# A change to a kernel

A Trainium2 kernel in Tile. Each change is traced through the code before it is run; then its result is given, and at the end why.

## The inputs

The reference program's inputs, by name, type and shape:

~~~text
x: float32 [64, 32, 512]
itok_B_0_15: int32 [64]
itok_B_6_15: int32 [64]
itok_Bx16_0_63: int32 [64, 16]
itok_B_207_1644: int32 [64]
L0_cond_weights: float32 [16, 32, 32]
L1_cond_base_weight: float32 [512, 512]
L1_cond_base_bias: float32 [512]
L1_cond_lora_A_w: float32 [32, 16, 512]
L1_cond_lora_B_w: float32 [32, 512, 16]
L2_cond_Wq: float32 [4096, 512]
L2_cond_Wk: float32 [1024, 512]
L2_cond_Wv: float32 [1024, 512]
L2_cond_Wo: float32 [512, 4096]
L2_cond_q_norm_w: float32 [128]
L2_cond_k_norm_w: float32 [128]
L2_cond_k_cache: float32 [64, 32, 8, 128]
L2_cond_v_cache: float32 [64, 32, 8, 128]
L3_cond_weights: float32 [16, 32, 32]
~~~

## The kernel

This version passes the check below. Parts that the changes do not touch are left out, as marked.

~~~python
import math
from contextlib import ExitStack
import numpy as np
import concourse.bass as bass
import concourse.tile as tile
from concourse import mybir
from concourse._compat import with_exitstack
from concourse.masks import make_identity
F32 = mybir.dt.float32
I32 = mybir.dt.int32
AF = mybir.ActivationFunctionType
ALU = mybir.AluOpType
AX = mybir.AxisListType
PSUM = bass.MemoryType.PSUM
DRAM = bass.MemoryType.DRAM
# ... lines 16 to 23 left out
P = 128
B, S, HID = 64, 32, 512
NT = B * S // P
NB = P // S
NC = HID // P
D = 128
HK, REP = 8, 4
NPAIR = HK // 2
NG = 2
KG = HK // NG
L = 512
LA = L + S
PAGES, PSIZE = 64, 32
NPP = L // PSIZE
# ... lines 38 to 43 left out
CUT = 9 * PSIZE
# ... lines 45 to 71 left out
):
# ... lines 73 to 82 left out
    const = ctx.enter_context(tc.tile_pool(name="const", bufs=1))
    dram = ctx.enter_context(tc.tile_pool(name="dram", bufs=1, space=DRAM))
    wpool = ctx.enter_context(tc.tile_pool(name="weights", bufs=1))
    small = ctx.enter_context(tc.tile_pool(name="small", bufs=4))
# ... lines 87 to 89 left out
    ident = const.tile([P, P], F32, name="ident")
    make_identity(nc, ident)
    def same_batch(pool):
        same = pool.tile([P, P], F32, name="same")
        nc.gpsimd.memset(same, 0.0)
        for j in range(NB):
            nc.gpsimd.memset(same[j * S : (j + 1) * S, j * S : (j + 1) * S], 1.0)
        return same
    lane = const.tile([P, 1], I32, name="lane")
    nc.gpsimd.iota(lane, pattern=[[0, 1]], base=0, channel_multiplier=1)
# ... lines 100 to 105 left out
    lane32_f, lane16_f = lanes("lane32", S), lanes("lane16", RANK)
    def rows_of(pool, name, source, n, size, lanes, times=1.0, first=0.0, tag=None):
        i = pool.tile([P, n], I32, name=name, tag=tag or name)
        for c in range(0, n, 64):
# ... lines 110 to 114 left out
            nc.vector.tensor_scalar(i[:, c : c + m], f[:, :m], times, first, ALU.mult, ALU.add)
        return i
    cond_rows = rows_of(
        const, "cond_rows", ints_sb[:, I_COND : I_COND + NT], NT, S, lane32_f
# ... lines 119 to 123 left out
    def channel_diagonal(pool, same, table, t):
        rows = pool.tile([P, S], F32, name="mix_rows", bufs=2)
        gather(rows, table, cond_rows[:, t : t + 1])
        diag = pool.tile([P, NB, S], F32, name="mix_diag", bufs=4)
        nc.vector.tensor_tensor(
            diag,
            rows.unsqueeze(1).to_broadcast([P, NB, S]),
            same.rearrange("p (j c) -> p j c", j=NB),
            ALU.mult,
        )
        return diag
    w_sb = {}
    def load_kv_weights(g, kind, i, queue=nc.sync):
        if i == 0:
            w_sb[kind] = wpool.tile(
                [P, NC, KG * D], F32, name=f"w{'kv'[kind]}{g}", tag=f"w{kind}"
            )
        queue.dma_start(
# ... lines 142 to 144 left out
    def load_q_weights(g, k, i, queue=nc.sync):
        if i == 0:
            w_sb["q", k] = wpool.tile([P, NC, REP * D], F32, name=f"wq{g}_{k}", tag=f"w{2 + k}")
        part = slice(i * NC // 2, (i + 1) * NC // 2)
        queue.dma_start(out=w_sb["q", k][:, part], in_=wq[KG * g + k][:, part])
    def load_o_weights(k, i, queue=nc.sync):
        if i == 0:
            tag = f"w{(1, 0, 2, 3, 4, 5, 6, 7)[k]}"
            w_sb["o", k] = wpool.tile([P, REP, HID], F32, name=f"wo{k}", tag=tag)
        part = slice(i * REP // 2, (i + 1) * REP // 2)
        queue.dma_start(out=w_sb["o", k][:, part], in_=wo[k][:, part])
    x_dram = [dram.tile([P, HID], F32, name=f"x_{t}") for t in range(NT)]
    xT_dram = [dram.tile([P, NC, P], F32, name=f"xT_{t}") for t in range(NT)]
    xS_dram = [dram.tile([P, 2, NC, P], F32, name=f"xS_{p}") for p in range(NT // 2)]
    rot_dram = [dram.tile([P, 2, 2, D], F32, name=f"rot_{t}") for t in range(NT)]
    kT_dram = [dram.tile([PAGES, D, KG * PSIZE], F32, name=f"kT_{g}") for g in range(NG)]
    v_dram = [dram.tile([PAGES * PSIZE, KG * D], F32, name=f"v_{g}") for g in range(NG)]
    vn_dram = [
# ... lines 163 to 169 stand in the diff
        [dram.tile([P, KG * REP, P], F32, name=f"o_{g}_{t}") for t in range(NT)] for g in range(NG)
    ]
    with ExitStack() as l2:
        proj = ExitStack()
        proj_pool = proj.enter_context(tc.tile_pool(name="proj", bufs=1, side="right"))
        first = ExitStack()
        first_pool = first.enter_context(tc.tile_pool(name="first", bufs=1, side="right"))
        start = ExitStack()
        start_pool = start.enter_context(tc.tile_pool(name="start", bufs=1, side="right"))
        ps_s = l2.enter_context(tc.tile_pool(name="ps_s", bufs=1, space=PSUM))
        ps_t = l2.enter_context(tc.tile_pool(name="ps_t", bufs=1, space=PSUM))
        ps_m = l2.enter_context(tc.tile_pool(name="ps_m", bufs=1, space=PSUM))
        ps_a = first.enter_context(tc.tile_pool(name="ps_a", bufs=1, space=PSUM))
        room = {}
        LAG = 2
        VLAG = LAG + 1
        SLOTS = NB * KG
        steps = [(g, t) for g in range(NG) for t in range(NT)]
        units = [(s, j) for s in range(len(steps)) for j in range(NB)]
        lo, hi = slice(0, NC // 2), slice(NC // 2, NC)
        class Turn:
            def __init__(self, g, c, pool, bufs):
                self.g, self.c, self.pool, self.bufs = g, c, pool, bufs
                self.first = 2 * g * PAGES * PSIZE + c * P
                self.rows = pool.tile([P, 2, 2 * D], F32, name="page_rows", bufs=bufs)
                nc.sync.dma_start(out=self.rows, in_=self.cached(0))
            def cached(self, what):
                return bass.AP(
                    tensor=kv_cache.tensor,
                    offset=kv_cache.offset + self.first * 4 * D + what * 2 * D,
                    ap=[[4 * D, P], [PAGES * PSIZE * 4 * D, 2], [1, 2 * D]],
                )
            def turn(self):
                if self.g:
                    self.ps = ps_t.tile([P, HID], F32, name="pageT_ps", tag="t")
                else:
                    self.ps = ps_s.tile([P, 2 * HID], F32, name="s_ps")
                for k in range(KG):
                    nc.tensor.transpose(
                        self.ps[:, k * P : (k + 1) * P],
                        self.rows[:, k // 2, (k % 2) * D : (k % 2 + 1) * D],
                        ident,
                    )
            def keep(self):
                self.turned = self.rows.rearrange("d i f -> d (i f)").rearrange(
                    "d (p k s) -> d p k s", p=4, k=KG
                )
                nc.scalar.copy(
                    self.turned, self.ps[:, :HID].rearrange("d (k p s) -> d p k s", k=KG, p=4)
                )
            def store(self):
# ... lines 221 to 225 left out
                nc.sync.dma_start(
                    out=kT_dram[self.g][4 * c : 4 * c + 4].rearrange("p d f -> d p f"),
                    in_=self.turned.rearrange("d p k s -> d p (k s)"),
                )
        norm_w = {}
        def angles():
# ... lines 232 to 240 left out
            pos = start_pool.tile([P, NT], F32, name="pos")
            nc.vector.tensor_scalar(
                pos, ints_sb[:, I_POS : I_POS + NT], 1.0, lane32_f, ALU.mult, ALU.add
            )
            n = NT * D // 2
            trig = w_sb["trig"] = wpool.tile([P, 2, NT, D // 2], F32, name="trig", tag="w8")
            first_two = wpool.tile([P, 2, NT, D // 2], F32, name="angles", tag="w6")
# ... lines 248 to 252 left out
            nc.vector.tensor_tensor(
                angle,
                pos.unsqueeze(2).to_broadcast([P, NT, D // 2]),
                freq.unsqueeze(1).to_broadcast([P, NT, D // 2]),
# ... lines 257 to 284 left out
            for name, scale in (("q", -SCALE * ROOT), ("k", ROOT)):
                raw = raw_of[name]
                for what in ("cos", "sin"):
                    norm_w[name, what] = start_pool.tile(
                        [P, 2, D // 2], F32, name=f"{name}_{what}"
# ... lines 290 to 294 left out
        def rotary(t):
            if t < 2:
                step = pair_of[0].steps[t]
                step.rot = {kind: rotary_tile(pair_of[0], kind, t) for kind in "qk"}
# ... lines 299 to 301 left out
            for kind in "qk":
                for i, what in enumerate(("cos", "sin")):
                    nc.vector.tensor_tensor(
                        (step.rot if t < 2 else rot_of[t])[kind][:, i, :].rearrange(
# ... lines 306 to 317 left out
        def store_rotary(t):
            rot = pair_of[0].steps[t].rot if t < 2 else rot_of.pop(t)
            for i, kind in enumerate("qk"):
                nc.sync.dma_start(out=rot_dram[t][:, i], in_=rot[kind])
        class First:
            def __init__(self, t):
                self.t = t
            def load(self):
                t = self.t
                self.x = first_pool.tile([P, HID], F32, name="x_sb", bufs=4)
                nc.sync.dma_start(out=self.x, in_=x[t * P : (t + 1) * P, :])
            def fetch(self):
                self.rows = first_pool.tile([P, S], F32, name="mix_rows", bufs=2)
                gather(self.rows, w0, cond_rows[:, self.t : self.t + 1])
                if self.t:
                    self.fetch_b()
            def fetch_b(self):
                if self.t % 2 == 0:
                    at = slice(self.t // 2, self.t // 2 + 1)
                    lora["b"] = first_pool.tile([P, HID], F32, name="b_rows", bufs=2)
                    gather(lora["b"], lora_b, lora["rows"][:, at])
                self.b_rows = lora["b"]
            def fetch_a(self):
# ... lines 341 to 346 stand in the diff
                    self.rows.unsqueeze(1).to_broadcast([P, NB, S]),
# ... lines 348 to 366 stand in the diff
                    nc.tensor.transpose(
                        self.ps_of_turn[:, c, :], src[:, c * P : (c + 1) * P], ident
                    )
            def turn_a(self):
                self.turn(lora["a"], "aT", "to")
                self.ps_of_a = self.ps_of_turn
            def keep_a(self):
# ... lines 374 to 381 stand in the diff
            def ranks(self):
                self.h = ps_a.tile([P, P], F32, name="h_ps", tag="tx")
                for c in range(NC):
                    nc.tensor.matmul(
                        self.h,
                        lhsT=lora["aT"][:, c, :],
                        rhs=self.xT[:, c, :],
                        start=(c == 0),
                        stop=(c == NC - 1),
                    )
            def own_ranks(self):
                self.hT = first_pool.tile([P, P], F32, name="hT", bufs=2)
                nc.vector.tensor_tensor(self.hT, self.h, lora["mask"][self.t % 2], ALU.mult)
            def linear(self, chunks):
                if chunks[0] == 0:
                    self.ps = ps_a.tile([P, HID], F32, name="l1_ps", tag="l")
                for c in chunks:
                    nc.tensor.matmul(
                        self.ps,
                        lhsT=self.xT[:, c, :] if c < NC else self.hT,
                        rhs=lora["base"][:, c, :] if c < NC else self.b_rows,
                        start=(c == 0),
                        stop=(c == NC),
                    )
            def turn_out(self):
                self.turn(self.x, "x2T", "to")
            def keep_out(self):
                p, i = divmod(self.t, 2)
                pool = first_pool if p or i else proj_pool
                name = "ab"[i]
                self.x2T = pool.tile([P, NC, P], F32, name=f"x_{name}")
                nc.scalar.copy(self.x2T, self.ps_of_turn)
                if (p, i) == (0, 0):
                    pair_of[0].x[name] = self.x2T
            def sums(self):
                p = self.t // 2
                pool = first_pool if p else proj_pool
                a, b = first_of[self.t - 1].x2T, self.x2T
                s = pool.tile([P, NC, P], F32, name="x_12")
                nc.vector.tensor_tensor(s[:, lo], b[:, lo], b[:, hi], ALU.add)
                nc.vector.tensor_tensor(s[:, hi], s[:, lo], a[:, lo], ALU.subtract)
                r = pool.tile([P, NC, P], F32, name="x_34")
# ... lines 424 to 426 left out
                if p == 0:
                    pair_of[0].x["12"], pair_of[0].x["34"] = s, r
            def queue(self):
                return nc.sync if self.t < NT - 3 else nc.gpsimd
            def store_x(self):
                self.queue().dma_start(out=x_dram[self.t], in_=self.x)
            def store(self):
                self.queue().dma_start(out=xT_dram[self.t], in_=self.x2T)
            def store_sums(self):
                for i in (0, 1):
# ... lines 437 to 442 stand in the diff
                mask_i, pattern=[[-RANK, NB], [0, S]], base=-i * P // 2, channel_multiplier=1
            )
            low = first_pool.tile([P, P], F32, name="mask_low", tag="mix_diag", bufs=2)
            mask = first_pool.tile([P, P], F32, name=f"lora_mask{i}")
            nc.vector.tensor_scalar(low, mask_i, 0.0, None, ALU.is_ge)
            nc.vector.tensor_scalar(mask, mask_i, float(RANK), None, ALU.is_lt)
            nc.vector.tensor_tensor(mask, mask, low, ALU.mult)
            return mask
        class Step:
            def __init__(self, s):
                self.g, self.t = steps[s]
                self.rot = {}
        class Pair:
            def __init__(self, i):
                self.g, p = divmod(i, NT // 2)
                self.first = p == 0
                self.last = p == NT // 2 - 1
                self.p = p
                self.x = {}
                self.steps = []
                for j in (0, 1):
                    s = step_of[2 * i + j] = Step(2 * i + j)
                    self.steps.append(s)
            def load(self, name):
# ... lines 467 to 472 left out
                n = NC // 2 if name == "b" else NC
                self.x[name] = proj_pool.tile([P, n, P], F32, name=f"x_{name}2" if name == "b" else f"x_{name}")
                nc.sync.dma_start(out=self.x[name], in_=src)
            def load_rotary(self, kind):
                for i, step in enumerate(self.steps):
                    step.rot[kind] = rotary_tile(self, kind, i)
                    nc.sync.dma_start(
                        out=step.rot[kind], in_=rot_dram[step.t][:, "qk".index(kind)]
                    )
        KV = "kv"
        def block_sum(b, what):
# ... lines 484 to 487 left out
            if what != 3 and w_sb[key, what] is None:
                shape = [P, NC // 2, REP * D] if b == KV else [P, 2, NC // 2, REP * D]
# ... lines 490 to 507 left out
        class Block:
# ... lines 509 to 517 left out
            def __init__(self, pair, b, slots):
                self.pair, self.b, self.slots = pair_of[pair], b, slots
            def project(self, i, c):
                x, half, w = self.ORDER[i]
                if c == 0 and i % 2 and self.slots[2 * i] in range(front + 22, -2):
                    self.ps = ps_s.tile([P, 2 * HID], F32, name="s_ps")[:, :HID]
                elif c == 0:
                    self.ps = ps_m.tile([P, HID], F32, name="proj_ps", tag="m")
                nc.tensor.matmul(
                    self.ps,
# ... lines 528 to 538 left out
            def take(self, i):
# ... lines 540 to 543 left out
                elif i == 1:
                    self.early = self.late if self.b == KV else self.new()
# ... lines 546 to 548 left out
                elif i == 3:
                    if self.b == KV:
                        self.early = self.new()
                    self.v = (self.early if self.b == KV else self.late)[:, 1]
# ... lines 553 to 560 left out
            def store_values(self, i):
                step = self.pair.steps[i]
                nc.sync.dma_start(
                    out=vn_dram[step.g][step.t], in_=self.late[:, i].rearrange("p h d -> p (h d)")
                )
        class Norm:
            def __init__(self, block, i):
                self.block, self.i = block, i
                self.ss = small.tile([P, 2, REP], F32, name="ss")
            def squares(self, half):
                block = self.block
                self.raw = block.late if self.i == 1 else block.early
                sq = proj_pool.tile([P, D], F32, name="sq")
                for h in range(REP):
# ... lines 575 to 577 left out
            def power(self):
                nc.gpsimd.tensor_scalar(self.ss, self.ss, D * EPS, None, ALU.add)
                self.rstd = small.tile([P, 2 * REP], F32, name="rstd")
                nc.gpsimd.tensor_tensor(
                    self.rstd,
                    self.ss.rearrange("p i h -> p (i h)"),
                    minus_half.to_broadcast([P, 2 * REP]),
                    ALU.pow,
                )
            def scale(self):
                raw = self.raw.rearrange("p i h d -> p (i h) d")
                nc.vector.tensor_tensor(
                    raw, raw, self.rstd.unsqueeze(2).to_broadcast([P, 2 * REP, D]), ALU.mult
                )
            def turns(self, what, d):
                if self.i == KV:
                    rot = self.block.pair.rot_k[:, :, what, d]
                    return rot.unsqueeze(2).to_broadcast([P, 2, REP, d.stop - d.start])
                rot = self.block.pair.steps[self.i].rot["q"][:, what, d]
                return rot.unsqueeze(1).to_broadcast([P, 2 * REP, d.stop - d.start])
            def heads(self, x):
                return x if self.i == KV else x.rearrange("p i h d -> p (i h) d")
            def straight(self):
                self.a = proj_pool.tile([P, 2, REP, D], F32, name="rot_a", bufs=2)
                nc.vector.tensor_tensor(
                    self.heads(self.a), self.heads(self.raw), self.turns(0, slice(0, D)), ALU.mult
                )
            def swapped(self):
                self.b = proj_pool.tile([P, 2, REP, D], F32, name="rot_b")
                half = D // 2
                for i in (0, 1):
                    dst, src = [slice(j * half, (j + 1) * half) for j in (i, 1 - i)]
                    nc.vector.tensor_tensor(
                        self.heads(self.b)[..., dst],
                        self.heads(self.raw)[..., src],
# ... lines 613 to 618 left out
            def turn(self):
                self.turned = self.raw.rearrange("p i h d -> p (i h d)").rearrange(
                    "p (c m s) -> p c m s", c=NC, s=S
                )
                nc.vector.transpose(
                    self.turned, self.a.rearrange("p i h (c e) -> p c (i h) e", c=NC)
                )
            def store(self):
                pair = self.block.pair
                for i in (0, 1) if self.i == KV else (self.i,):
                    step = pair.steps[i]
                    if self.i == KV:
# ... lines 631 to 645 stand in the diff
                self.s, self.j = units[u]
                g, t = steps[self.s]
                self.g, self.t = g, t
                b = t * NB + self.j
                self.kT = room["kT"].tile([P, NPP + 1 + KG, KG, PSIZE], F32, name="kT")
                at = b * NC
                for i in range(NPP // NC):
                    _, page = nc.values_load_multi_w_load_instructions(
                        table[i * S : i * S + 1, at : at + NC],
                        engines=[SP],
                        min_val=0,
# ... lines 657 to 659 left out
                    for c in range(NC):
                        nc.sync.dma_start(
                            out=self.kT[:, c * (NPP // NC) + i].rearrange("p k s -> p (k s)"),
# ... lines 663 to 665 left out
            def fetch_values(self):
                at = slice(self.b * NC + len(self.v), self.b * NC + len(self.v) + 1)
                v = room["v"].tile([P, KG * D], F32, name="v_sb", bufs=8)
                gather(v, v_dram[self.g][:, :], v_rows[:, at])
                self.v.append(v)
            def mask(self):
                self.pen = room["attn"].tile([P, LA], F32, name="pen")
                nc.gpsimd.tensor_scalar(
                    self.pen, key_f, seq_f[:, self.b : self.b + 1], BIG, ALU.is_ge, ALU.mult
                )
            def fetch_new(self):
                self.v_new = room["v"].tile([P, D], F32, name="v_new", bufs=NB)
                nc.sync.dma_start(
                    out=self.v_new,
                    in_=vn_dram[self.g][self.t][self.j * S : (self.j + 1) * S, :].rearrange(
                        "s (k d) -> k s d", k=KG
# ... lines 682 to 690 stand in the diff
                self.sm, self.total, self.pT = {}, {}, {}
            def scores(self, k):
                q = self.kT[:, NPP + 1 + k].rearrange("p h s -> p (h s)")
                ps = ps_s.tile([P, 2 * HID], F32, name="s_ps")
                last_scores[:] = [ps]
                first, n1 = HID - CUT, CUT // PSIZE
                nc.tensor.matmul(
                    ps[:, first:HID], lhsT=q, rhs=self.kT[:, :n1, k, :], start=True, stop=True
                )
                nc.tensor.matmul(
                    ps[:, HID : first + LA], lhsT=q, rhs=self.kT[:, n1 : NPP + 1, k, :], start=True, stop=True
                )
                sm = self.sm[k] = room["attn"].tile([P, LA], F32, name="sm", bufs=3)
                top = small.tile([P, 1], F32, name="top")
                nc.vector.tensor_tensor_reduce(
                    out=sm,
                    in0=ps[:, first : first + LA],
# ... lines 708 to 715 left out
                nc.scalar.activation(sm, sm, AF.Exp, bias=top, scale=-1.0, accum_out=total)
# ... lines 717 to 722 left out
            def flip_new(self):
                if last_scores:
                    ps = last_scores.pop()[:, :P]
                else:
                    ps = ps_s.tile([P, 2 * HID], F32, name="s_ps")[:, :P]
                nc.tensor.transpose(ps, self.new.rearrange("p k s -> p (k s)"), ident)
                self.pT_new = room["attn"].tile([P, P], F32, name="pT_new", bufs=NB)
                nc.scalar.copy(self.pT_new, ps)
            def flip(self, k):
                ps = ps_t.tile([P, NC, P], F32, name="pT_ps", tag="t")
                for c in range(NC):
                    nc.tensor.transpose(ps[:, c, :], self.sm[k][:, c * P : (c + 1) * P], ident)
                pT = self.pT[k] = room["attn"].tile([P, NC, P], F32, name="pT")
                nc.vector.tensor_copy(pT, ps)
            def values(self, k, chunks):
                if self.j == 0 and chunks[0] == 0:
                    o_of[self.s, k] = room["o"].tile([P, NB, P], F32, name="o_ps", tag=f"o{k}")
# ... lines 740 to 748 left out
            def values_new(self):
                for k in range(KG):
                    rows_k = slice(k * S, (k + 1) * S)
                    nc.tensor.matmul(
                        o_of[self.s, k][:, self.j, :],
                        lhsT=self.v_new[rows_k, :],
                        rhs=self.pT_new[rows_k, :],
                        start=False,
                        stop=(self.j == NB - 1),
                        skip_group_check=True,
                    )
        def finish(s, k, copy):
            o_ps = o_of.pop((s, k))
            if s == len(steps) - 1 and k == KG - 1:
# ... lines 763 to 769 stand in the diff
                o_ps.rearrange("p j (h s) -> p h j s", h=REP),
# ... lines 771 to 778 stand in the diff
        def at(slot, where, do, *args):
            plan.setdefault((slot, where), []).append((do, args))
        def run(slot, where):
            for do, args in plan.pop((slot, where), ()):
                do(*args)
        step_of, pair_of, unit_of, turn_of, first_of = {}, {}, {}, {}, {}
        o_of, oT_of, rot_of = {}, {}, {}
        pieces = []
        busy = {}
        ROOM = 2.0
        COST = {"scale": 1.2, "straight": 1.2, "swapped": 1.3, "turn": 1.2}
        NEXT = {"scale": "straight", "straight": "swapped", "swapped": "turn"}
        def norm_piece(slot):
            for piece in pieces:
                ready, norm, name = piece
                if ready <= slot and busy.get(slot, 0) + COST[name] <= ROOM:
                    break
            else:
                return
            busy[slot] = busy.get(slot, 0) + COST[name]
            getattr(norm, name)()
# ... lines 800 to 806 stand in the diff
                at(slot + 1, "take", norm.sum)
            pieces[at_piece] = (slot + 2 * later, norm, NEXT[name])
        def begin_norm(slot, norm):
            at(slot + 1, "power", norm.power)
            pieces.append((slot + 2, norm, "scale"))
        def begin_block(pair, b, slots):
            block = Block(pair, b, slots)
            norms = [Norm(block, KV)] if b == KV else [Norm(block, 0), Norm(block, 1)]
            for i in range(7):
                for c in (0, 1):
                    at(slots[2 * i + c], "pe", block.project, i, c)
                last = slots[2 * i + 1]
                at(last, "act" if i == 0 else "take" if last < 0 else "dve", block.take, i)
                if b == KV:
                    squares = {4: (0, 0), 5: (0, 1)}.get(i)
                    if i in (1, 6):
                        at(last, "store", block.store_values, i // 5)
                else:
                    squares = {1: (0, 0), 4: (0, 1), 5: (1, 1), 6: (1, 0)}.get(i)
                if squares:
                    norm = norms[squares[0]]
                    at(last, "act", norm.squares, squares[1])
                    if i == (5 if b == KV else (4, 6)[squares[0]]):
                        at(last, "pe", begin_norm, last, norm)
                busy[last] = busy.get(last, 0) + 0.7 * (0, 1, 1, 1, 1, 2, 1)[i]
        def call(table, key, name, *args):
            getattr(table[key], name)(*args)
# ... lines 834 to 846 stand in the diff
                        at(home + w, "store", make, pair_of, i + 1, Pair, i + 1)
                    at(home + w, "store", call, pair_of, i + 1, "load", name)
            if i == 0:
                at(home + 4, "store", call, pair_of, 0, "load", "b")
            if i:
                at(home + 2, "fetch", call, pair_of, i, "load_rotary", "k")
                at(home + 9, "fetch", call, pair_of, i, "load_rotary", "q")
            for b, slots in (
                (KV, (0, 0, 1, 2, 3, 3, 4, 5, 6, 6, 7, 8, 9, 9)),
                (0, (10, 11, 12, 12, 13, 14, 15, 15, 16, 17, 18, 18, 19, 20)),
                (1, (21, 21, 22, 23, 24, 24, 25, 26, 27, 27, 28, 29, 30, 30)),
            ):
                slots = [home + w for w in slots]
                at(slots[0], "fetch", begin_block, i, b, slots)
# ... lines 861 to 876 left out
            if p == NT // 2 - 1:
                if g == NG - 1:
                    loads = [(load_o_weights, k) for k in range(2 * KG)]
                else:
                    loads = [(load_kv_weights, g + 1, k) for k in (1, 0)]
                    loads += [(load_q_weights, g + 1, k) for k in range(KG)]
                if g == NG - 1:
                    places = (
                        (7, 8), (11, 12), (16, 18), (20, 21), (23, 25), (36, 38), (27, 29), (24, 26)
                    )
                else:
                    places = ((3, 4), (9, 10), (14, 15), (21, 22), (25, 26), (32, 33))
                for slots, load in zip(places, loads):
                    for j, w in enumerate(slots):
# ... lines 891 to 897 stand in the diff
            f = [first_of, t]
            at(home - 5 if t > 1 else begin, "fetch", make, *f, First, t)
            at(home - 4 if t > 1 else begin, "fetch", call, *f, "load")
            at(max(begin, home - 4) if t > 1 else begin, "pool", call, *f, "fetch")
            if t % 2 == 0:
# ... lines 903 to 911 stand in the diff
                turned.reverse()
                products.reverse()
# ... lines 914 to 920 stand in the diff
            at(home + 2, "pe", call, *f, "linear", (3, 4))
            at(home + 2, "power", call, *f, "add")
            at(home + 3, "store", call, *f, "store_x")
            at(home + 3, "turn", call, *f, "turn_out")
            at(home + 3, "keep", call, *f, "keep_out")
            at(home + 4, "store", call, *f, "store")
# ... lines 927 to 944 stand in the diff
            home = front + 6 + max(c - 1, 0) * 10 // NT
# ... lines 946 to 957 stand in the diff
        def early_tile(name):
            pool, tag = (wpool, "w8") if name == "a11" else (o_pools[0], "a11" if name == "s3" else name)
            early[name] = pool.tile([P, KG * REP, P], F32, name="o_in", tag=tag)
        def fetch_o(name, i):
            if i == 0:
                early_tile(name)
            part = slice(i * KG * REP // 2, (i + 1) * KG * REP // 2)
            g, t = int(name[2]) - 1, int(name[1]) - 1
            nc.gpsimd.dma_start(out=early[name][:, part], in_=o_dram[g][t][:, part])
        def early_sum(dst, a, b, op, i):
            if dst not in early:
                early_tile(dst)
            part = slice(i * KG * REP // 2, (i + 1) * KG * REP // 2)
            dst, a, b = [early[name][:, part] for name in (dst, a, b)]
# ... lines 972 to 975 left out
        def early_product(name, operand, group, half, i):
# ... lines 977 to 979 left out
            nc.tensor.matmul(
                early[name][:, : HID // 2],
                lhsT=early[operand][:, i, :],
                rhs=w_sb["o", group * KG + i // REP][:, i % REP, columns],
                start=(i == 0),
                stop=(i == KG * REP - 1),
            )
        def early_keep(name):
            ps = early[name]
            tag = {"p1": "w9", "p2": "w10", "p7": "w11"}[name]
            early[name] = wpool.tile([P, HID // 2], F32, name=name, tag=tag)
            nc.scalar.copy(early[name], ps[:, : HID // 2])
        home = n - 33
# ... lines 993 to 997 left out
        ):
            for i, w in enumerate(slots):
                at(home + w, "store", fetch_o, name, i)
# ... lines 1001 to 1004 left out
        ):
            for i in range(KG * REP):
                at(home + begins + i * over // (KG * REP), "pe", early_product, *what, i)
# ... lines 1008 to 1018 left out
        def slot(i):
            run(i, "fetch")
            run(i, "pool")
            new, k = None, i % KG
            if 0 <= i < n:
                new = unit_of[i // KG]
                new.scores(k)
            old = unit_of[(i - VLAG) // KG] if i >= VLAG else None
            if old:
                old.values((i - VLAG) % KG, (0, 1))
            turned = unit_of[(i - LAG) // KG] if LAG <= i < n + LAG else None
            if turned:
                turned.flip((i - LAG) % KG)
            if old:
                old.values((i - VLAG) % KG, (2, 3))
            if turned and (i - LAG) % KG == KG - 1:
                turned.flip_new()
            if new:
                new.divide(k)
            if old and (i - VLAG) % SLOTS == SLOTS - 1:
                for u in range(old.u - NB + 1, old.u + 1):
                    unit_of[u].values_new()
                for c in range(KG):
                    last = old.s == len(steps) - 1
# ... lines 1043 to 1045 left out
                    at(behind + 1, "store", store, old.s, c)
# ... lines 1047 to 1049 left out
            run(i, "late")
            run(i, "power")
            norm_piece(i)
            run(i, "turn")
            if i >= 0:
                run(i, "dve")
            norm_piece(i)
            norm_piece(i)
            run(i, "dve")
            run(i, "keep")
            run(i, "act")
# ... lines 1061 to 1066 stand in the diff
                    out=adapt_sb[i * P // 2 : (i + 1) * P // 2, :],
                    in_=bass.AP(
                        tensor=ints.tensor,
                        offset=ints.offset + I_ADAPT + i,
                        ap=[[2 * N_INT, P // 2], [2, NT // 2]],
                    ),
# ... lines 1073 to 1098 stand in the diff
                    nc.vector.tensor_copy(key_f, key_i)
                    nc.vector.memset(key_f[:, L:], -BIG)
                    v_rows = rows_of(const, "v_rows", table, B * NC, PSIZE, lane32_f)
# ... lines 1102 to 1108 stand in the diff
                    room["pages"] = pages.enter_context(
                        tc.tile_pool(name="pages", bufs=1, side="right")
                    )
                    room["v"] = l2.enter_context(tc.tile_pool(name="v", bufs=2))
                    room["attn"] = l2.enter_context(tc.tile_pool(name="attn", bufs=2))
                    room["o"] = l2.enter_context(tc.tile_pool(name="ps_o", bufs=1, space=PSUM))
                if i == SLOTS * NT + 8:
                    pages.close()
                if i == n - 27:
                    assert not pieces
                    proj.close()
                    o_pools.append(
                        ctx.enter_context(tc.tile_pool(name="o_first", bufs=1, side="right"))
                    )
                slot(i)
            run(n + VLAG, "store")
        assert not plan and not pieces, plan
        assert next(more, "end") == "end"
    with ExitStack() as l3:
        sums = l3.enter_context(tc.tile_pool(name="sums", bufs=1))
        pool = l3.enter_context(tc.tile_pool(name="out", bufs=1))
        psum = l3.enter_context(tc.tile_pool(name="out_ps", bufs=2, space=PSUM))
        HALF = HID // 2
        def block(g, half):
            cols = slice(half * HALF, (half + 1) * HALF)
            return [w_sb["o", KG * g + k][:, :, cols] for k in range(KG)]
        def new_block(name):
            w = sums.tile([P, KG, REP, HALF], F32, name=name)
# ... lines 1137 to 1140 left out
        def product(o, w):
            ps = psum.tile([P, HID], F32, name="out_ps", tag="p", bufs=6)
            for i in range(KG * REP):
                nc.tensor.matmul(
                    ps[:, :HALF],
                    lhsT=o[:, i, :],
                    rhs=w[i // REP][:, i % REP, :],
                    start=(i == 0),
                    stop=(i == KG * REP - 1),
                )
            return ps[:, :HALF]
        def add(dst, a, b):
            nc.vector.tensor_tensor(dst, a, b, ALU.add)
        w11, w_3, w21, w22 = block(0, 0), block(0, 1), block(1, 0), block(1, 1)
        lo, hi = slice(0, HALF), slice(HALF, HID)
        def mixed(t, x3, diag):
            ps = psum.tile([P, HID], F32, name="mix_ps")
            nc.tensor.matmul(
                ps, lhsT=diag.rearrange("p j c -> p (j c)"), rhs=x3, start=True, stop=True
            )
            y = pool.tile([P, HID], F32, name="y", bufs=2)
            add(y, ps, x3)
            nc.sync.dma_start(out=out[t * P : (t + 1) * P, :], in_=y)
        same = same_batch(pool)
        with tc.manual_schedule(engines=ENGINES):
            waiting = []
            for pair in range(NT // 2):
                t = 2 * pair
                names = ("a11", "a12", "a21", "a22")
                if pair:
                    a11, a12, a21, a22 = [
                        (pool if pair % 2 and name < "a2" else o_pools[0]).tile(
                            [P, KG * REP, P], F32, name="o_in", tag=name
# ... lines 1174 to 1180 left out
                x3 = [pool.tile([P, HID], F32, name="x3", bufs=4) for _ in (0, 1)]
                for i in (0, 1):
                    nc.sync.dma_start(out=x3[i], in_=x_dram[t + i])
                if pair:
# ... lines 1185 to 1187 left out
                    s3 = wpool.tile([P, KG * REP, P], F32, name="s3", tag="w8")
# ... lines 1189 to 1220 left out
                diag = [channel_diagonal(pool, same, w3, t + i) for i in (0, 1)]
                p_4 = product(a22, w_4)
                add(x3[1][:, lo], p_4, x3[1][:, lo])
                waiting = [(t + i, x3[i], diag[i]) for i in (0, 1)]
# ... lines 1225 to 1246 left out
):
# ... lines 1248 to 1250 left out
        return np.repeat(np.asarray(v).reshape(NT, NB).T, S, axis=0)
# ... lines 1252 to 1294 left out
    args.append(nc.dram_tensor("out", (B * S, HID), F32, kind="ExternalOutput").ap())
# ... lines 1296 to 1299 left out
~~~

## The check

Each version is built for the chip and then run in the instruction-level simulator with its race detector on. The run must end, and the outputs must be finite and agree with the reference within bounds. A version can fail by a data race, a semaphore race, a deadlock, NaN or inf, wrong values, a read of memory that it has not written, or a refusal by the build. The simulator fills memory that was never written with NaN and refuses most reads of bytes that still belong to an earlier tile. Tile gives a tile its slot at its first write; tiles of one tag take their slots in the order in which the code first writes them, while other ready work may be reordered; a deadlock over slots is found when the kernel is built.

## Change 1, to the kernel above

~~~diff
--- before.py
+++ after.py
@@ -163,7 +163,7 @@
         [dram.tile([P, KG * D], F32, name=f"vn_{g}_{t}") for t in range(NT)] for g in range(NG)
     ]
     qk_dram = [
-        [dram.tile([NB, D, (1 + KG) * P], F32, name=f"qk_{g}_{t}") for t in range(NT)]
+        [dram.tile([P, NC, (1 + KG) * P], F32, name=f"qk_{g}_{t}") for t in range(NT)]
         for g in range(NG)
     ]
     o_dram = [
@@ -341,6 +341,7 @@
                 lora["a"] = first_pool.tile([P, HID], F32, name="a_rows")
                 gather(lora["a"], lora_a, lora["rows"][:, self.t // 2 : self.t // 2 + 1])
             def diagonal(self):
+                nc.vector.tensor_tensor(self.rows, self.rows, lora["eye"], ALU.add)
                 self.diag = first_pool.tile([P, NB, S], F32, name="mix_diag", tag="mix_diag", bufs=2)
                 nc.vector.tensor_tensor(
                     self.diag,
@@ -348,19 +349,8 @@
                     same.rearrange("p (j c) -> p j c", j=NB),
                     ALU.mult,
                 )
-            def mix(self):
-                self.ps = ps_a.tile([P, HID], F32, name="mix_ps", tag="mix")
-                nc.tensor.matmul(
-                    self.ps,
-                    lhsT=self.diag.rearrange("p j c -> p (j c)"),
-                    rhs=self.x,
-                    start=True,
-                    stop=True,
-                )
             def add(self):
-                nc.vector.tensor_tensor(self.x, self.ps, self.x, ALU.add)
-            def bias(self):
-                nc.gpsimd.tensor_tensor(self.x, self.x, lora["bias"], ALU.add)
+                nc.vector.tensor_tensor(self.x, self.ps, lora["bias"], ALU.add)
             def turn(self, src, name, tag):
                 self.ps_of_turn = ps_a.tile([P, NC, P], F32, name=f"{name}_ps", tag=tag)
                 for c in range(NC):
@@ -374,8 +364,15 @@
                 lora["aT"] = first_pool.tile([P, NC, P], F32, name="aT")
                 nc.scalar.copy(lora["aT"], self.ps_of_a)
             def turn_x(self):
-                self.turn(self.x, "x1T", "tx")
-                self.ps_of_x = self.ps_of_turn
+                self.ps_of_x = ps_a.tile([P, NC, P], F32, name="x1T_ps", tag="mix")
+                for c in range(NC):
+                    nc.tensor.matmul(
+                        self.ps_of_x[:, c, :],
+                        lhsT=self.x[:, c * P : (c + 1) * P],
+                        rhs=self.diag.rearrange("p j c -> p (j c)"),
+                        start=True,
+                        stop=True,
+                    )
             def keep_x(self):
                 self.xT = first_pool.tile([P, NC, P], F32, name="x1T", bufs=2)
                 nc.scalar.copy(self.xT, self.ps_of_x)
@@ -437,6 +434,16 @@
                     self.queue().dma_start(out=xS_dram[self.t // 2][:, i], in_=self.s[i])
         lora = {}
         last_scores = []
+        def with_identity():
+            lora["eye"] = first_pool.tile([P, S], F32, name="eye")
+            nc.vector.tensor_tensor(lora["eye"], ident[:, :S], ident[:, S : 2 * S], ALU.add)
+            for j in range(2, NB):
+                nc.vector.tensor_tensor(
+                    lora["eye"], lora["eye"], ident[:, j * S : (j + 1) * S], ALU.add
+                )
+        def base_chunk(c):
+            part = lora["base"][:, c, c * P : (c + 1) * P]
+            nc.vector.tensor_tensor(part, part, ident, ALU.add)
         def own_ranks(i):
             mask_i = first_pool.tile([P, P], I32, name="mask_i")
             nc.gpsimd.iota(
@@ -631,15 +638,10 @@
                         heads, first, n = slice(i * REP, (i + 1) * REP), 0, P
                     else:
                         heads, first, n = slice(0, 2 * REP), (1 + 2 * self.block.b) * P, 2 * P
-                    for j in range(NB):
-                        nc.sync.dma_start(
-                            out=qk_dram[step.g][step.t][j][:, first : first + n].rearrange(
-                                "(c e) f -> e c f", c=NC
-                            ),
-                            in_=self.turned[j * S : (j + 1) * S, :, heads, :].rearrange(
-                                "e c m s -> e c (m s)"
-                            ),
-                        )
+                    nc.sync.dma_start(
+                        out=qk_dram[step.g][step.t][:, :, first : first + n],
+                        in_=self.turned[:, :, heads, :].rearrange("p c m s -> p c (m s)"),
+                    )
         class Unit:
             def __init__(self, u):
                 self.u = u
@@ -682,9 +684,11 @@
                     ),
                 )
             def fetch_heads(self):
-                nc.sync.dma_start(
-                    out=self.kT[:, NPP:].rearrange("p n k s -> p (n k s)"),
-                    in_=qk_dram[self.g][self.t][self.j],
+                nc.gpsimd.dma_start(
+                    out=self.kT[:, NPP:].rearrange("d n k s -> d (n k s)"),
+                    in_=qk_dram[self.g][self.t][self.j * S : (self.j + 1) * S].rearrange(
+                        "e c f -> c e f"
+                    ),
                 )
             def begin(self):
                 self.new = room["attn"].tile([P, KG, S], F32, name="p_new")
@@ -763,7 +767,7 @@
                 oT = room["kT"].tile([P, NPP + 1 + KG, KG, PSIZE], F32, name="kT")[:, :REP]
                 oT = oT.rearrange("p h k s -> p h (k s)")
             else:
-                oT = room["attn"].tile([P, REP, P], F32, name="oT", bufs=3)
+                oT = room["attn"].tile([P, REP, P], F32, name="oT", bufs=4)
             oT_of[s, k] = oT
             copy(
                 oT.rearrange("p h (j s) -> p h j s", j=NB),
@@ -771,8 +775,7 @@
             )
         def store(s, k):
             g, t = steps[s]
-            queue = nc.sync if k < 2 and s < len(steps) - 3 else nc.gpsimd
-            queue.dma_start(
+            nc.gpsimd.dma_start(
                 out=o_dram[g][t][:, k * REP : (k + 1) * REP], in_=oT_of.pop((s, k))
             )
         plan = {}
@@ -800,7 +803,7 @@
             at_piece = pieces.index(piece)
             if name == "turn":
                 pieces.pop(at_piece)
-                at(slot, "store", norm.store)
+                at(slot + 1, "fetch", norm.store)
                 return
             later = name == "swapped"
             if later:
@@ -834,13 +837,13 @@
         def make(table, key, what, *args, **kw):
             table[key] = what(*args, **kw)
         WINDOW = 2 * SLOTS
-        AHEAD = 6
+        AHEAD = 9
         n_pairs = len(steps) // 2
         for i in range(n_pairs):
             home = WINDOW * (i - 1) - AHEAD
             g, p = divmod(i, NT // 2)
             if i == 0:
-                at(home - 10, "fetch", make, pair_of, 0, Pair, 0)
+                at(home - 9, "fetch", make, pair_of, 0, Pair, 0)
             for w, name in ((23, "a"), (26, "12"), (29, "34"), (30, "b")):
                 if i + 1 < n_pairs:
                     if name == "a":
@@ -891,7 +894,7 @@
                         at(home + w, "store", *load, j, nc.gpsimd)
         n = KG * len(units)
         front = -WINDOW - AHEAD
-        begin = front - 10
+        begin = front - 9
         ready = front + 27
         for t in range(NT):
             home = front - 6 + 2 * t
@@ -903,9 +906,7 @@
                 at(home - 3 if t else begin, "pool", call, *f, "fetch_a")
                 if t == 0:
                     at(begin, "pool", call, *f, "fetch_b")
-            at(home - 2, "power", call, *f, "diagonal")
-            at(home - 1, "pe" if 0 < t < 4 else "late", call, *f, "mix")
-            at(home - 1, "power", call, *f, "add")
+            at(home - 1, "power", call, *f, "diagonal")
             turned = [name for name in "ax" if name == "x" or t % 2 == 0]
             products = [("ranks",), ("linear", (0, 1, 2))]
             if t == 0:
@@ -914,7 +915,6 @@
             for name in turned:
                 at(home, "turn", call, *f, f"turn_{name}")
                 at(home, "keep", call, *f, f"keep_{name}")
-            at(home + 1, "pool", call, *f, "bias")
             for product in products:
                 at(home + 1, "late", call, *f, *product)
             at(home + 1, "power", call, *f, "own_ranks")
@@ -927,18 +927,18 @@
             if t % 2:
                 at(home + 4, "dve", call, *f, "sums")
                 at(home + 5, "store", call, *f, "store_sums")
-            home = SLOTS * t + 9
+            home = SLOTS * t + 4
             at(home - 6, "fetch", lambda t: make(turn_of, t, Turn, 1, t, room["pages"], 1), t)
             at(home, "turn", call, turn_of, t, "turn")
             at(home, "keep", call, turn_of, t, "keep")
             at(home + 1, "store", call, turn_of, t, "store")
         for c in range(NT):
-            home = front + 6 + c if c > 3 else begin + 3 + c
+            home = front + 6 + c if c > 3 else begin + 4 + c
             key = -1 - c
             at(home - 3 if c > 3 else begin, "fetch", make, turn_of, key, Turn, 0, c, start_pool, 5)
-            where = "turn" if c > 3 else "pe" if c else "late"
+            where = "turn" if c > 3 else "pe"
             at(home, where, call, turn_of, key, "turn")
-            if 0 < c < 4:
+            if c < 4:
                 plan[home, where].insert(0, plan[home, where].pop())
             at(home, "keep", call, turn_of, key, "keep")
             at(home + 1, "store", call, turn_of, key, "store")
@@ -946,12 +946,12 @@
             at(home, "dve", rotary, c)
             at(home, "store", store_rotary, c)
         for u in range(len(units)):
-            at(KG * (u - 1) if u > 1 else ready + 3 * u, "fetch", make, unit_of, u, Unit, u)
+            at(KG * (u - 2) + 1 if u > 2 else ready + 3 * u, "fetch", make, unit_of, u, Unit, u)
             at(KG * (u - 1) + 1 if u else -2, "pool", call, unit_of, u, "mask")
             for c in range(NC):
                 at(KG * u - 2 + c, "pool", call, unit_of, u, "fetch_values")
             at(u // NB * SLOTS + 4 + 3 * (u % NB), "fetch", call, unit_of, u, "fetch_new")
-            at(KG * u - 2, "fetch", call, unit_of, u, "fetch_heads")
+            at(KG * u - (4 if u else 3), "fetch", call, unit_of, u, "fetch_heads")
             at(KG * u - 2, "act", call, unit_of, u, "begin")
         early = {}
         o_pools = []
@@ -1061,6 +1061,10 @@
             run(i, "store")
         same = same_batch(first_pool)
         with tc.manual_schedule(engines=ENGINES):
+            lora["base"] = first_pool.tile([P, NC, HID], F32, name="base_sb")
+            for c in range(NC):
+                nc.scalar.dma_start(out=lora["base"][:, c, :], in_=base_w[:, c, :])
+            with_identity()
             adapt_sb = first_pool.tile([P, NT // 2], I32, name="adapt_sb")
             for i in (0, 1):
                 nc.sync.dma_start(
@@ -1073,26 +1077,26 @@
                 )
             nc.sync.dma_start(out=table, in_=ints[:, I_TABLE:])
             lora["rows"] = rows_of(first_pool, "lora_rows", adapt_sb, NT // 2, RANK, lane16_f)
-            lora["base"] = first_pool.tile([P, NC, HID], F32, name="base_sb")
             lora["bias"] = first_pool.tile([P, HID], F32, name="bias_sb")
             slot(begin)
             more = angles()
             next(more)
-            nc.gpsimd.dma_start(out=lora["base"], in_=base_w)
             nc.gpsimd.dma_start(out=lora["bias"], in_=across(base_b, HID))
             for i in range(begin + 3, begin + 15):
                 for _ in range(1 + (begin + 5 < i < begin + 11)):
                     at(i, "store", next, more, None)
             for j in (0, 1):
-                at(begin + 5, "store", load_kv_weights, 0, 1, j)
-                at(begin + 6, "store", load_kv_weights, 0, 0, j)
+                at(begin + 4, "store", load_kv_weights, 0, 1, j)
+                at(begin + 5, "store", load_kv_weights, 0, 0, j)
             for c in range(2 * KG):
-                at(begin + 9 + c, "store", load_q_weights, 0, c // 2, c % 2)
+                at(begin + 8 + c, "store", load_q_weights, 0, c // 2, c % 2)
             for i in range(begin + 1, begin + 11):
                 slot(i)
                 if i == begin + 2:
                     lora["mask"] = [own_ranks(0), own_ranks(1)]
-                if i == begin + 9:
+                    for c in range(NC):
+                        base_chunk(c)
+                if i == begin + 8:
                     nc.vector.tensor_copy(seq_f, ints_sb[:, I_SEQ : I_SEQ + B])
                     key_i = wpool.tile([P, LA], I32, name="key_i", tag="w9")
                     nc.gpsimd.iota(key_i, pattern=[[1, LA]], base=0, channel_multiplier=0)
@@ -1102,7 +1106,7 @@
             for i in range(begin + 11, n + VLAG):
                 if i == ready - 1:
                     start.close()
-                    room["kT"] = l2.enter_context(tc.tile_pool(name="kT", bufs=2))
+                    room["kT"] = l2.enter_context(tc.tile_pool(name="kT", bufs=3))
                 if i == -2:
                     first.close()
                     pages = ExitStack()
~~~

### Trace

**1. The hunks, in order.**
- `qk_dram`: shape `[NB, D, 640]` becomes `[P, NC, 640]`.
- `First`: `diagonal` adds `lora["eye"]` into `rows`. `mix` and `bias` go. `add` becomes `ps + lora["bias"]`.
- `turn_x`: four matmuls against `diag`, PSUM tag "mix" instead of "tx".
- New helpers `with_identity` and `base_chunk`.
- `Norm.store`: one DMA instead of four.
- `fetch_heads`: gpsimd queue, reads `e c f -> c e f`.
- `oT` has bufs 4, and `store` always uses gpsimd.
- `norm.store` moves to "fetch" of slot+1.
- `AHEAD` 9; `begin = front - 9`; `Pair` 0 made at `home - 9`.
- First-layer plan entries moved; `Turn` homes moved.
- Units are made at `KG*(u-2)+1`; heads are fetched at `KG*u-4`, or at -3 for u = 0.
- `base_sb` loads on the scalar queue; weight loads and `key_i` come one slot earlier after `begin`; `kT` has bufs 3.

**2. Slot numbers.** KG = 4, NB = 4, SLOTS = 16, WINDOW = 32. So front = -41, begin = -50, ready = -14, n = 512. First-layer home(t) = -47 + 2t; pair i has home 32i - 41.

**3. Does the folded algebra give the same x?** `eye[p,s]` sums `ident[:, j*S:(j+1)*S]`, so it is 1 where p mod 32 = s. After the product with `same`, `diag` holds the old diagonal plus the 128x128 identity. `lhsT=x[:, chunk], rhs=diag` gives (diagᵀ x)ᵀ for that chunk, which is the transpose of the old mix plus x. `base_chunk(c)` adds 1 at row c*128+p, column c*128+p of the base matrix, so `linear` now also carries x1. `add` then supplies only the bias. The ranks still read `xT` without bias, as before, because the old `bias` ran a slot after `turn_x`. The values agree.

**4. Are the operands of `turn_x` legal?** The output is NC*P = 512 fp32, exactly one bank. Each matmul has start and stop set and disjoint columns. The Trainium skill (PSUM) says a first matmul clears bits of the bank and not its data, so finished columns survive. The old "mix" tag also held 512 fp32, so the bank count is unchanged. "mix" is written at home and copied by `keep_x` at home; the next writing is two slots later. `add` has one PSUM input, `self.ps`, and one SBUF input.

**5. Who writes the new names first?** `with_identity()` and the base DMAs come before `slot(begin)`. `same` exists before the schedule block. `bias` is loaded after slot -50 and first read at home(0)+2 = -45. `base_chunk` runs after slot -48; `linear` for t = 0 begins at home+1 = -46. `lora["mask"]` is set after -48 and read at -46. These close by position.

**6. Tag "mix_diag", bufs 2.** `diag` 0 is written at -48 and read at -47. Between them come `low` 0 and `low` 1, both of this tag. Can `low` 1 get a slot? `low` 0 dies at `mask, mask, low` in its own call, so one slot is free while `diag` 0 is held. The old numbers gave that overlap too: write -46, two `low` tiles, read -45. Next, `diag` 1 is at -46, after the read at -47. A middle trip writes t at home-1 and reads at home; t+2 writes at home+3.

**7. `mix_rows`, x and b rows.** `rows` t is last read at home-1; `fetch` t+2 is at home. x is loaded at home-4, so x(t+4) loads at home(t)+4, after `store_x` at home(t)+3. The x of t = 2 loads at -47 and is made at -48, both at or after -50. `fetch_a` of t = 2 at -46 follows `turn_a` of t = 0 at -47.

**8. Start-up order relative to front.** The generator's last call is at begin+14 = -36, "store". `rotary(0)` is at front+6 = -35, so the one lost slot still leaves it later. Weight loads keep their distance: begin+4 = front-5 for KV and begin+8 = front-1 for q, as before. `Pair` 0 is made at front-9 = -50, the first slot.

**9. Early page turns and `ps_s`.** c = 0..3 turn at -46..-43. c = 4..15 turn at -31..-20, the last in front+21. Projections borrow `s_ps` from front+22 = -19 onward. The pair 1 KV block begins pieces at -8 and -5; its third, at -2, is excluded by `range(front + 22, -2)`. Scores start at 0. No overlap. The last store is -19; `start` closes at -15; unit 0 reads pages at -14.

**10. Second-group turns.** home = 16t+4, fetch 16t-2. The first fetch is at -2, where `pages` opens before `slot(i)`. bufs = 1: stored at 16t+5, next fetch at 16t+14. The last store is 245; unit 64 is made at 4*62+1 = 249 and its values are fetched from 254. `pages` closes at 264. The old home of 16t+9 would have stored at 250, after 249, but home was moved along with it.

**11. `qk_dram` round trip.** `turned` is [p, c, m, s], p = 32j+e, where d = 32c+e. The store writes [128, 4, 128 or 256] on both sides. The fetch takes rows 32j..32j+31 as [4, 32, 640], so flattened order is 32c+e = d, matching `kT[:, NPP:]` of 128 x 640. Is 3-D against 2-D acceptable? `fetch_new` has that form, [4, 32, 128] into [128, 128], though on the sync queue. Here the DRAM side only permutes its outer dims and keeps `f` innermost, and the SBUF side takes its partitions from dim 0. The Trainium skill lists plain copies as allowed on the Pool queue.

**12. Is every head stored before its fetch is written?** Norm 0 of pair i begins at home+17, scales from home+19 and ends around home+27 = 32i-14; the fetch for u = 8i is at 32i-4. For pair 0 the fetch is at -3, against about -14. Norm 1 scales from 32i-9; its step's first fetch is at 32i+12. The store in slot+1's "fetch" adds one slot. The cushion holds.

**13. `kT` with three slots.** Unit u is made at 4u-7 and last read by `scores(3)` at 4u+3; unit u+3 is made at 4u+5. u = 0, 1, 2 are made at -14, -11, -8, and u = 3 at 5, after 3. Fetch 4u-4 follows creation 4u-7; the mask at 4u-3 does too. Unit 127 is made at 501 and read until 511. No slot cycle.

**14. Pool queue waits.** `fetch_heads` and `store` wait on stores or copies emitted earlier, and `norm.power` for those stores was emitted earlier too. No backward edge.

**15. Ending.** Pair 15: home 439, norm 1 from 471, finished well before `proj.close()` at 485. The o weights load by 477, before the early products, whose home is 479.

**16. Space.** `kT` grows by 21*128*4 = 10752 bytes and `oT` by 2048, with 128 for `eye`. The remaining tiles lie partly in left-out lines, so no total can be formed.

**17. Weighing.** The riskiest new access is the permuted `fetch_heads` read. It is closed by `"e c f -> c e f"` agreeing with `turned` as [p, c, m, s], and by the slot margin of step 12. What remains open is the 10.5 KiB `kT` growth against an unseen SBUF total, a possible build refusal. The forecast is that it passes.

Verdict before the run: it passes the check (chance of passing: 80 in 100).

### Result

The version passed the check. It also gave the right result on a Trainium2 chip.

## Why change 1 passed

A near version produced NaN or inf:

~~~text
NonfiniteError: qk_0_0_184 has 32768 nan elements, 40%
~~~

From that version to this one:

~~~diff
--- before.py
+++ after.py
@@ -804,5 +804,5 @@
             if name == "turn":
                 pieces.pop(at_piece)
-                at(slot + 1, "fetch", norm.store); print("STORE", slot+1, norm.i, norm.block.b)
+                at(slot + 1, "fetch", norm.store)
                 return
             later = name == "swapped"
@@ -838,5 +838,5 @@
             table[key] = what(*args, **kw)
         WINDOW = 2 * SLOTS
-        AHEAD = 7
+        AHEAD = 9
         n_pairs = len(steps) // 2
         for i in range(n_pairs):
@@ -952,5 +952,5 @@
                 at(KG * u - 2 + c, "pool", call, unit_of, u, "fetch_values")
             at(u // NB * SLOTS + 4 + 3 * (u % NB), "fetch", call, unit_of, u, "fetch_new")
-            at(KG * u - 4, "fetch", call, unit_of, u, "fetch_heads")
+            at(KG * u - (4 if u else 3), "fetch", call, unit_of, u, "fetch_heads")
             at(KG * u - 2, "act", call, unit_of, u, "begin")
         early = {}
~~~

The most breakable place is the DRAM round trip through `qk_dram`: `fetch_heads` must be issued after the last `norm.store` for its step. The rule comes from the code: `run` performs a plan list in order, and an entry added at run time goes behind those planned beforehand.

By the printed busy costs, the last store for step 0 of a pair is block 1's norm 0. Where `block_sum` adds no busy cost, it begins at home+27, scales at home+30 because home+29 is already at 1.4, and turns at home+34; the store runs in "fetch" of home+35. In pairs 0, 7 and 8, where `block_sum` adds cost, it runs in "fetch" of home+36.

With `AHEAD = 9` that is 32i-6, and 32i-5 in pairs 0, 7 and 8. The heads are fetched at 32i-4, and at -3 for unit 0. The margin is two slots, for unit 0 too, and one slot in pairs 7 and 8.

With `AHEAD = 7` pair 0's store lands in "fetch" of -3, while `KG * u - 4` had placed `fetch_heads` in "fetch" of -4, so the read goes first. The message fits: one unit reads 32x4x640 = 81920 elements, and 32768 is 40%, the 256 columns of one query block. The name `qk_0_0` is the tensor of g = 0, t = 0, which is step 0 of pair 0. Its KV store (home+17) and block 0 store (home+25) come before that read, so the missing block is block 1.

`AHEAD = 9` clears every pair; the later fetch adds a slot for unit 0. Either edit alone: not run.

The trace in hindsight. Step 12 decided the right place with wrong counts. Its "begins at home+17, scales from home+19 and ends around home+27 = 32i-14" follows block 0 only. Block 1's norm 0 also writes step 0's heads: it begins at home+27, turns at home+34 = 32i-7 and is stored at 32i-6, each of the last two one slot later in pairs 0, 7 and 8. So "against about -14" is false: the last store for step 0 of pair 0 is at -5, and the margin to -3 is two slots. "Norm 1 scales from 32i-9" is one slot early where `block_sum` adds no busy cost: norm 0's swapped piece (1.3) fills home+32, so block 1's norm 1 scales at home+33 = 32i-8; in pairs 0, 7 and 8 it is one slot later still. The "norm 1 from 471" of step 15 is early by the same slot. Neither changes its conclusion. Step 17 leans on that margin. The pass settles the space doubt of step 16, which rested on left-out tiles, and the legality of the permuted read in step 11. That the early products in step 15 come after the o-weight loads rests partly on left-out lines.

To carry over. When a store and the fetch that reads it are both moved in a slot plan, follow the last block that writes those bytes, with its busy costs, and check the order inside a shared slot's list.
